# A change to a kernel

A Trainium2 kernel in raw Bass. Each change is traced through the code before it is run; then its result is given, and at the end why.

## The inputs

From the reference program:

~~~python
kernel_name = 'mk_macaron_d1_jaxref_r8_1d2403'
_drawn_inputs = setup_inputs
def setup_inputs(seed: int=0):
    np.random.seed(seed)
    _w = jnp.asarray
    def _L0_attn_setup():
        import jax, jax.numpy as jnp
        import numpy as np
        FP32_EPS = 1.1920929e-07
        def rms_norm(x):
            return x * jax.lax.rsqrt(jnp.mean(x * x, axis=-1, keepdims=True) + FP32_EPS)
        key = jax.random.key(seed)
        k1, k2, k3, k4 = jax.random.split(key, 4)
        n_embd, n_qkv = (128, 128)
        B, T = (4, 1024)
        def casted_init(k, out_f, in_f):
            s = 3.0 ** 0.5 * in_f ** (-0.5)
            return jax.random.uniform(k, (out_f, in_f), jnp.float32, -s, s)
        return {'x': jax.random.normal(k1, (B, T, n_embd), jnp.float32), 'w_qkv': casted_init(k2, 3 * n_qkv, n_embd), 'w_swiglu': casted_init(k3, 2 * n_embd, n_qkv), 'w_out': casted_init(k4, n_embd, n_embd)}
    _L0_attn_in = _L0_attn_setup()
    def _L0_ffn_setup():
        import jax, jax.numpy as jnp
        import numpy as np
        B, S, D, F, E, NS, K = (2, 128, 128, 512, 8, 8, 2)
        FS = F // NS
        key = jax.random.key(seed)
        ks = jax.random.split(key, 8)
        scale = 0.02
        return {'hidden_states': jax.random.normal(ks[0], (B, S, D), jnp.float32), 'gate_W': jax.random.normal(ks[1], (E, D), jnp.float32) * scale, 'w1_e': jax.random.normal(ks[2], (E, D, F), jnp.float32) * scale, 'w3_e': jax.random.normal(ks[3], (E, D, F), jnp.float32) * scale, 'w2_e': jax.random.normal(ks[4], (E, F, D), jnp.float32) * scale, 'w1_s': jax.random.normal(ks[5], (NS, D, FS), jnp.float32) * scale, 'w3_s': jax.random.normal(ks[6], (NS, D, FS), jnp.float32) * scale, 'w2_s': jax.random.normal(ks[7], (NS, FS, D), jnp.float32) * scale}
    _L0_ffn_in = _L0_ffn_setup()
    _d = {'L0_attn_x': _L0_attn_in['x'], 'L0_attn_w_qkv': _L0_attn_in['w_qkv'], 'L0_attn_w_swiglu': _L0_attn_in['w_swiglu'], 'L0_attn_w_out': _L0_attn_in['w_out'], 'L0_ffn_gate_W': _L0_ffn_in['gate_W'], 'L0_ffn_w1_e': _L0_ffn_in['w1_e'], 'L0_ffn_w3_e': _L0_ffn_in['w3_e'], 'L0_ffn_w2_e': _L0_ffn_in['w2_e'], 'L0_ffn_w1_s': _L0_ffn_in['w1_s'], 'L0_ffn_w3_s': _L0_ffn_in['w3_s'], 'L0_ffn_w2_s': _L0_ffn_in['w2_s']}
    _x0 = _d['L0_attn_x']
    _d['L0_attn_x'] = jax.random.normal(jax.random.fold_in(jax.random.key(seed), 1), (16, 256, 128), dtype=_x0.dtype)
    del _x0
    return _d
def setup_inputs(seed=0):
    import zlib
    import numpy as np
    out = dict(_drawn_inputs(seed))
    spreads = {}
    factors = {'L0_attn_w_qkv': 5.879,
     'L0_attn_w_swiglu': 5.195,
     'L0_attn_w_out': 5.105,
     'L0_ffn_gate_W': 8.0,
     'L0_ffn_w1_e': 8.0,
     'L0_ffn_w3_e': 8.0,
     'L0_ffn_w2_e': 8.0,
     'L0_ffn_w1_s': 8.0,
     'L0_ffn_w3_s': 8.0,
     'L0_ffn_w2_s': 8.0}
    for name, (base, spread) in spreads.items():
        noise = np.random.default_rng([zlib.crc32(name.encode()), seed]).standard_normal(out[name].shape)
        drawn = base * np.exp(spread * noise) if base else spread * noise
        out[name] = jnp.asarray(drawn.astype(out[name].dtype))
    for name, factor in factors.items():
        out[name] = (out[name] * factor).astype(out[name].dtype)
    return out
~~~

## The kernel

This version passes the check below. Parts that the changes do not touch are left out, as marked.

~~~python
import concourse.bass as bass
from concourse import mybir
from contextlib import ExitStack
P = 128
D = 128
NT = 4096
TILES = NT // P
E = 8
TOPK = 2
F = 512
FT = F // P
CH = 4
CHUNKS = TILES // CH
SEQ = 256
BATCHES = NT // SEQ
TB = SEQ // P
TILES_R = TOPK * NT // P + E
GT = 4
GROUPS = TILES_R // GT
RUN = TOPK * NT // P + E - 1
# ... lines 21 to 23 left out
BATCH = 4
DEEP = 4
BATCHES_P = TOPK * TILES // BATCH
# ... lines 27 to 30 left out
WCOLS = 1024
WPARTS = E * F // WCOLS
EARLY = ({c: 1 for c in range(5, CHUNKS + 1)}, {})
EARLY_LAG = 2
LOW_LAG = (4, CHUNKS)
TAKEN = [sum(e.values()) for e in EARLY]
# ... lines 37 to 50 left out
ACT_STAGES = [("tanh_g", 8), ("gate_results", 0), ("denominator", 6), ("copy_yT", 7), ("copy_anT", 4),
              ("weights", 5), ("squares", 4)]
PE_STAGES = [("cumulate", 6), ("transpose_y", 7), ("project", 9), ("transpose_xn", 4), ("qkv", 4),
             ("swiglu", 7)]
LN_STEPS = {}
for c in range(CHUNKS - 1):
    added = CH // TB * (c + 1) + dict(DVE_STAGES)["add_attention"]
    LN_STEPS.setdefault(max(BATCHES + max(c - 1, 0), added), []).append(c)
# ... lines 59 to 64 stand in the diff
i32 = mybir.dt.int32
ALU = mybir.AluOpType
ACT = mybir.ActivationFunctionType
X_AXIS = mybir.AxisListType.X
class Step:
    def __init__(self, r, u, unroll, first):
# ... lines 71 to 73 left out
    def of(cls, i, unroll):
        return cls(i // unroll, i % unroll, unroll, i)
# ... lines 76 to 79 left out
def pipelined(eng, stages, count, unroll, guard=2, at=None, straight=False):
    deepest = max(d for _, d in stages)
    head = count if straight else -(-(deepest + guard) // unroll) * unroll
    def static(k):
        if at and k in at:
            at[k]()
        for stage, d in stages:
            i = k - d
            if 0 <= i < count:
                stage(Step.of(i, unroll))
    for k in range(min(head, count)):
        static(k)
    if count > head:
        with eng.Fori(0, (count - head) // unroll) as r:
            for u in range(unroll):
                for stage, d in stages:
                    k = head + u - d
                    stage(Step(r + k // unroll, k % unroll, unroll, k))
    for k in range(count, count + deepest):
        static(k)
# ... lines 100 to 106 left out
def macaron(nc, x, w_qkvT, w_swigluT, w_outT, gateT, w1_e, w3_e, w2_e, w1_s, w3_s, w2_s, out):
    ctx = ExitStack()
    with ctx:
# ... lines 110 to 115 left out
        tokens = nc.dram_tensor("tokens", [NT, D], fp32, kind="Internal").ap()
        results = nc.dram_tensor("results", [(TOPK * TILES + TILES_R) * P, D], fp32, kind="Internal").ap()
# ... lines 118 to 127 left out
        W13H = sb("W13H", [P, 2, E * F], fp32r)
        memory = overlaid([("W13", [P, 2, E * F], fp32)], [("YF", [P, TOPK, TILES, D], fp32)],
                          [("W13L", [P, 2, E * F], fp32r)])
        W13, W13L, YF = memory["W13"], memory["W13L"], memory["YF"]
        W2 = sb("W2", [P, E * FT * D])
        W13SH = sb("W13SH", [P, 2, F], fp32r)
        memory = overlaid([("W13S", [P, 2, F], fp32)], [("W13SL", [P, 2, F], fp32r)])
        W13S, W13SL = memory["W13S"], memory["W13SL"]
        W2S = sb("W2S", [P, FT, D])
        GATE = sb("GATE", [P, P])
# ... lines 138 to 140 left out
        ident = sb("ident", [P, P])
        ones = sb("ones", [P, P])
        upto = sb("upto", [P, P])
        before = sb("before", [P, P], bf16)
        ones16 = sb("ones16", [P, P], bf16)
        rev_e = sb("rev_e", [P, E])
        not_first = sb("not_first", [P, E, TILES])
        tile_no = sb("tile_no", [P, TILES_R])
        own_row = sb("own_row", [P, TILES_R])
# ... lines 150 to 153 left out
        ln_stats = sb("ln_stats", [P, 2, CH, 6])
        ln_mv = sb("ln_mv", [P, 2, CH, 2])
        ln_var = sb("ln_var", [P, 2, CH])
        ln_rstd = sb("ln_rstd", [P, 2, CH])
# ... lines 158 to 161 left out
        chosen_rows = sb("chosen_rows", [P, E], bf16)
        tile_bits = sb("tile_bits", [P, 2, E], i32)
        ntile = sb("ntile", [P, E])
        tend = sb("tend", [P, E])
        tstart = sb("tstart", [P, E])
        base = sb("base", [P, E])
        tile_e = sb("tile_e", [P, TILES_R])
        w_off = sb("w_off", [P, TILES_R], i32)
        posf = sb("posf", [P, TOPK, TILES])
        pos = sb("pos", [P, TOPK, TILES], i32)
        pos_bits = sb("pos_bits", [P, 2, TOPK, TILES], i32)
        pos_part = sb("pos_part", [P, 2, TOPK * TILES])
        gates = sb("gates", [P, TOPK, TILES])
        found = sb("found", [P, TILES_R])
        spare = sb("spare", [P, TILES_R])
        source = sb("source", [P, TILES_R], i32)
        target = sb("target", [P, TILES_R], i32)
# ... lines 179 to 187 left out
        memory = overlaid(
            [("xTH", [P, 2, GT, P], fp32r), ("xTL", [P, 2, GT, P], fp32r)],
            [(name, [P, TILES, E], fp32) for name in ("logit", "prob", "cand", "onehot0", "onehot1", "pick")] +
            [(name, [P, E, TILES], fp32) for name in ("chosen", "cum")] +
            [("tile_cmp", [P, TILES_R, E], fp32)])
        xTH = memory["xTH"]
        xTL = memory["xTL"]
        logit = memory["logit"]
        prob = memory["prob"]
        cand = memory["cand"]
        onehot = [memory[f"onehot{k}"] for k in range(TOPK)]
# ... lines 199 to 202 left out
        memory = overlaid(
            [("hr", [P, 2, F], fp32),
             ("hT", [P, 2, FT, P], fp32),
             ("yout", [P, 2, GT, D], fp32)],
            [("XN", [P, TILES, D], fp32)])
        hr = memory["hr"]
        hT = memory["hT"]
# ... lines 210 to 222 stand in the diff
        in_tile = memory["in_tile"]
        pair = memory["pair"]
        memory = overlaid(
            [("xn", [P, 2, TB, D], fp32),
             ("anT", [P, 2, TB * P], fp32),
             ("sq", [P, 2, TB, D], bf16),
             ("wkv", [P, 2, TB, 2, D], fp32),
             ("tq", [P, 2, TB, D], fp32),
             ("den", [P, 2, TB, D], fp32),
             ("rec", [P, 2, TB, D], fp32),
             ("ysc", [P, 2, TB, D], fp32),
             ("ya", [P, 2, TB, D], fp32),
             ("yT", [P, 2, TB * P], fp32),
             ("tg", [P, 2, TB * P], fp32),
# ... lines 237 to 243 stand in the diff
        sq = memory["sq"]
        wkv = memory["wkv"]
        tq = memory["tq"]
        den = memory["den"]
        rec = memory["rec"]
        ysc = memory["ysc"]
        ya = memory["ya"]
        yT = memory["yT"]
        tg = memory["tg"]
        ag = memory["ag"]
# ... lines 254 to 260 stand in the diff
        psH = ps("psH", [P, 2, 512])
        psT = ps("psT", [P, 512])
        psY = ps("psY", [P, 512])
        x_in = [sem(f"x_in{c}") for c in range(CHUNKS)]
        small_in = sem("small_in")
        experts_in = sem("experts_in")
        attn_in = sem("attn_in")
# ... lines 268 to 276 left out
        xn_done = sem("xn_done")
        xnT_psum = sem("xnT_psum")
        xnT_done = sem("xnT_done")
        xnT_high = sem("xnT_high")
        xnT_split = sem("xnT_split")
        logits_done = sem("logits_done")
        logits_out = sem("logits_out")
# ... lines 284 to 340 left out
        kv_done = sem("kv_done")
# ... lines 342 to 352 left out
        at_added = sem("at_added")
        psQKV = [psG, psH]
        last_y = [psY, psT]
        block = ctx.enter_context(nc.Block())
        CONSTS = 13
        SHARED = CHUNKS * FT
        front = [chunks * FT for chunks in FRONT]
# ... lines 360 to 381 left out
        results_v = results[0:TOPK * NT, :].rearrange("(k i p) d -> p k i d", k=TOPK, p=P)
        @block.sync
        def _(sp):
            for c in range(CHUNKS):
                sp.dma_start(X[:, c * CH:(c + 1) * CH, :], x_v[:, c * CH:(c + 1) * CH, :]).then_inc(x_in[c], 16)
                if c == 1:
                    for dst, src in ((GATE[:, :], gateT), (W13S[:, 0, :], w1_s), (W13S[:, 1, :], w3_s),
# ... lines 389 to 394 left out
            for l in range(2):
                def keep_tokens(s):
                    sp.wait_ge(xn_done, s.i + (l * CHUNKS + 1))
                    chunk = bass.ds(s.i * CH, CH)
                    sp.dma_start(tokens_v[:, chunk, :], XN[:, chunk, :]).then_inc(tokens_out, 16)
# ... lines 400 to 427 left out
        def _(pool):
# ... lines 429 to 460 left out
            def add_routed(s):
# ... lines 462 to 465 left out
                if s.first == FRONT[0] * CH // TB:
                    pool.wait_ge(sh_added, CHUNKS)
                pool.tensor_tensor(xs, xs, Y[:, s.u % 4, 0, :, :], ALU.add).then_inc(add_link, 1)
                wait_apart(pool, add_link, s.i + 1)
                pool.tensor_tensor(xs, xs, Y[:, s.u % 4, 1, :, :], ALU.add).then_inc(routed_added, 1)
            for l in range(2):
                def low_xnT(s):
                    wait_apart(pool, xnT_high, s.i + (l * CHUNKS + 1))
                    chunk = bass.ds(s.i * CH * P, CH * P)
                    pool.tensor_tensor(XNTL[:, chunk], XNT[:, chunk], XNTH[:, chunk].bitcast(fp32), ALU.subtract)\
                        .then_inc(xnT_split, 1)
# ... lines 477 to 480 left out
                for c in range(CHUNKS + LOW_LAG[l]):
                    if c < CHUNKS and (l == 0 or c >= POOL_AHEAD):
                        scale_ln(l, Step.of(c, 2))
                    if l == 0 and c == 3:
                        low_shared()
                    if c >= LOW_LAG[l]:
                        low_xnT(Step.of(c - LOW_LAG[l], 2))
                if l == 0:
                    pool.wait_ge(experts_in, 48)
                    pool.wait_ge(tile_made, 1)
                    for j in range(2 * WPARTS):
                        w, cols = j % 2, bass.ds(j // 2 * WCOLS, WCOLS)
                        pool.tensor_copy(W13H[:, w, cols], W13[:, w, cols]).then_inc(w_high, 1)
                        pool.wait_ge(w_high, j + 1)
                        pool.tensor_tensor(W13L[:, w, cols], W13[:, w, cols],
                                           W13H[:, w, cols].bitcast(fp32), ALU.subtract).then_inc(w_split, 1)
                pool.wait_ge(tokens_out, 16 * CHUNKS * (l + 1))
                pool.wait_ge(table_done, l + 1)
                pool.wait_ge(u_full, shared_at(l, RING * FT - 1) + 1)
# ... lines 500 to 546 left out
                def qkv_rsqrt(s):
                    pool.wait_ge(ss_done, s.i + 1)
                    pool.wait_ge(rms_terms, s.i + 1)
                    if s.past(2):
                        pool.wait_ge(kv_done, s.i - 1)
# ... lines 552 to 557 left out
                if l == 0:
                    stages = {"qkv_rsqrt": qkv_rsqrt, "add_routed": add_routed, "residual": residual,
                              "at_rsqrt": at_rsqrt, "mean_square": mean_square}
                    def scale_ahead(chunks):
                        def run():
                            for c in chunks:
                                scale_ln(1, Step.of(c, 2))
                        return run
                    pipelined(pool, [(stages[n], d) for n, d in POOL_STAGES], BATCHES, 4, straight=True,
                              at={k: scale_ahead(chunks) for k, chunks in LN_STEPS.items() if k < POOL_END})
        @block.vector
        def _(dve):
# ... lines 570 to 573 left out
            TE = [P, TILES, E]
            ET = [P, E, TILES]
            def stats(l, s):
                if l == 0:
                    dve.wait_ge(x_in[s.i], 16)
                else:
                    dve.wait_ge(at_added, CH // TB * (s.i + 1))
                base = 2 * CHUNKS * l
                for t in range(CH):
                    i = dve.bn_stats(ln_stats[:, s.u % 2, t, :], X[:, s.i * CH + t, :])
                i.then_inc(ln_link, 1)
                dve.wait_ge(ln_link, base + 2 * s.i + 1)
                for t in range(CH):
# ... lines 587 to 591 left out
            def normalise(l, s):
                dve.wait_ge(ln_scaled, s.i + (l * CHUNKS + 1))
                for t in range(CH):
                    i = dve.tensor_scalar(XN[:, s.i * CH + t, :], X[:, s.i * CH + t, :],
                                          ln_mv[:, s.u % 2, t, 0:1], ln_rstd[:, s.u % 2, t:t + 1],
                                          ALU.subtract, ALU.mult)
                i.then_inc(xn_done, 1)
            for l in range(2):
                def gated(hidden, s, turn):
                    dve.wait_ge(silu_done, turn + 1)
                    dve.wait_ge(u_full, turn + 1)
                    dve.tensor_tensor(hidden, silu[:, s.u % 2, :], psU[:, s.u % 2, :], ALU.mult).then_inc(h_done, 1)
# ... lines 604 to 609 stand in the diff
                    xs = X[:, c * CH:(c + 1) * CH, :].rearrange("p t d -> p (t d)")
                    dve.scalar_tensor_tensor(xs, psH[:, c % 2, :], 0.25 / NS, xs, ALU.mult, ALU.add)\
                       .then_inc(sh_added, 1)
                done = [0]
                def shared_steps(n):
                    for _ in range(n):
                        k = done[0]
                        done[0] += 1
                        if k < front[l]:
                            gated_shared(Step.of(k, 2 * FT))
                        if k >= 6 and k % FT == 6 % FT and k // FT <= FRONT[l]:
                            add_shared(k // FT - 1)
                for c in range(CHUNKS + 1 + EARLY_LAG):
                    if c < CHUNKS and (l == 0 or c >= LN_AHEAD):
                        stats(l, Step.of(c, 2))
                    if 0 < c <= CHUNKS and (l == 0 or c >= LN_AHEAD):
                        normalise(l, Step.of(c - 1, 2))
                    if l == 0:
                        shared_steps(EARLY[l].get(c - EARLY_LAG, 0))
# ... lines 629 to 636 left out
                dve.wait_ge(logits_out, CHUNKS * (l + 1))
                route.then(dve.tensor_reduce(row_a[:, :], logit[:, :, :], X_AXIS, ALU.max))
                dve.tensor_tensor(cand[:, :, :], logit[:, :, :], wide(row_a[:, :], TE), ALU.subtract)\
# ... lines 640 to 643 left out
                route.then(dve.scalar_tensor_tensor(logit[:, :, :], onehot[0][:, :, :], LEAST, cand[:, :, :],
                                                    ALU.mult, ALU.add))
                dve.tensor_reduce(second[:, :], logit[:, :, :], X_AXIS, ALU.max).then_inc(second_found, 1)
                dve.wait_ge(second_found, l + 1)
                route.then(dve.tensor_tensor(logit[:, :, :], logit[:, :, :], wide(second[:, :], TE), ALU.subtract))
                shared_steps(1)
                first_of(1, logit[:, :, :])
# ... lines 651 to 660 left out
                def slots_of():
                    flat = "p e i -> p (e i)"
                    dve.wait_ge(ranked, l + 1)
                    route.then(dve.tensor_scalar(tile_bits[:, 0, :], psY[:, E:2 * E], float(P - 1), None, ALU.add))
# ... lines 665 to 667 left out
                    route.then(dve.tensor_tensor_scan(tend[:, :], ones[:, 0:E], ntile[:, :], 0.0,
                                                      ALU.mult, ALU.add))
                    route.then(dve.tensor_tensor(tstart[:, :], tend[:, :], ntile[:, :], ALU.subtract))
                    dve.scalar_tensor_tensor(base[:, :], tstart[:, :], float(P), psY[:, 0:E], ALU.mult, ALU.add)\
# ... lines 672 to 679 left out
                    for k in range(TOPK):
                        route.then(dve.tensor_tensor(pick[:, :, :], cum[:, :, :].rearrange("p e i -> p i e"),
                                                     onehot[k][:, :, :], ALU.mult))
                        route.then(dve.tensor_reduce(posf[:, k, :], pick[:, :, :], X_AXIS, ALU.add))
                    route.then(dve.tensor_copy(pos[:, :, :], posf[:, :, :]))
                    dve.tensor_scalar(pos_bits[:, 0, :, :], pos[:, :, :], P - 1, None, ALU.bitwise_and)
                    route.then(dve.tensor_scalar(pos_bits[:, 1, :, :], pos[:, :, :], P.bit_length() - 1, None,
                                                 ALU.logical_shift_right))
                    route.then(dve.tensor_copy(pos_part[:, :, :],
# ... lines 689 to 694 stand in the diff
                    cmp3 = [P, BATCH, TILES_R]
                    dve.tensor_tensor(in_tile[:, b % DEEP, :, :], column[:, 0:TILES_R].unsqueeze(1).to_broadcast(cmp3),
                                      wide(pos_part[:, 1, at], cmp3), ALU.is_equal).then_inc(tile_made, 1)
                    for m in range(BATCH):
                        i = dve.tensor_scalar(at_place[:, b % DEEP, m, :], column[:, :],
                                              pos_part[:, 0, b * BATCH + m:b * BATCH + m + 1], None, ALU.is_equal)
                    i.then_inc(place_made, 1)
                def experts():
                    cmp3 = [P, TILES_R, E]
# ... lines 704 to 706 left out
                    dve.tensor_scalar(w_off[:, :], tile_e[:, :], float(E - 1), float(F),
                                      ALU.min, ALU.mult).then_inc(w_off_done, 1)
                def table():
                    dve.wait_ge(batch_used, BATCHES_P * (l + 1))
                    place, rest = psT[:, 0:TILES_R], psT[:, TILES_R:2 * TILES_R]
# ... lines 712 to 718 left out
                    route.then(dve.tensor_scalar(spare[:, :], found[:, :], float(NT + P) - 0.5, float(-NT),
# ... lines 720 to 734 left out
                taken = 0
                for k in range(SHARED):
                    if k == front[l] + 6 % FT:
                        copy_xT(Step.of(0, 2 * GT))
                    if k == done[0]:
                        shared_steps(1)
                    for _ in range(PLAN[l].get(k, 0)):
                        batch(taken)
                        taken += 1
# ... lines 744 to 756 left out
                def copy_y(s):
# ... lines 758 to 766 left out
                    dve.tensor_copy(yout[:, par, :, :].rearrange("p t d -> p (t d)"), psY[:, :]).then_inc(y_done, 1)
                pipelined(dve, [(gated_routed, 2), (copy_y, 4), (copy_xT_later, 0)], RUN, 2 * GT,
                          straight=True)
                if l == 1:
                    halves = [(c, k) for c in DVE_CHUNKS for k in range(TOPK)]
                    added = [0]
                    def add_half():
                        c, k = halves[added[0]]
                        if k == 0:
                            dve.wait_ge(yf_in[c], 16 * TOPK)
                        elif k > 0:
                            dve.wait_ge(last_link, (added[0] + 1) // 2)
                        if c >= FRONT[1] and (k == TOPK - 1 or c < CHUNKS - 1):
                            dve.wait_ge(sh_added, CHUNKS + c + 1)
                        added[0] += 1
                        for t in range(c * CH, (c + 1) * CH):
                            i = dve.scalar_tensor_tensor(X[:, t, :], YF[:, k, t, :], gates[:, k, t:t + 1], X[:, t, :],
                                                         ALU.mult, ALU.add)
                        i.then_inc(last_link if k < TOPK - 1 else last_added, 1)
                    def add_sums(n):
                        dve.wait_ge(last_summed, n + 1)
                        chunk = slice(PE_CHUNKS[n] * CH, (PE_CHUNKS[n] + 1) * CH)
                        xs = X[:, chunk, :].rearrange("p t d -> p (t d)")
                        dve.tensor_tensor(xs, xs, last_y[n % 2][:, :], ALU.add).then_inc(last_added_sums, 1)
                    for k in range(front[1], SHARED):
                        gated_shared(Step.of(k, 2 * FT))
                        if k % FT == 6 % FT and k // FT > FRONT[1]:
                            add_shared(k // FT - 1)
# ... lines 795 to 806 left out
                for k in range(front[0], SHARED):
                    gated_shared(Step.of(k, 2 * FT))
# ... lines 809 to 837 left out
                def weigh_v(s):
                    dve.wait_ge(w_done, s.i + 1)
                    for t in range(TB):
                        i = dve.scalar_tensor_tensor(wkv[:, s.u, t, 1, :], psQKV[s.u][:, t, 2 * D:3 * D],
                                                     at_fac[:, s.u, 2, t:t + 1], wkv[:, s.u, t, 0, :],
                                                     ALU.mult, ALU.mult)
                    i.then_inc(kv_done, 1)
# ... lines 845 to 868 left out
                def add_attention(s):
# ... lines 870 to 872 left out
                    dve.scalar_tensor_tensor(xs, psY[:, 0:TB * D], 0.5, xs, ALU.mult, ALU.add)\
                       .then_inc(at_added, 1)
                stages = {"weigh_v": weigh_v, "gate_u": gate_u, "add_attention": add_attention,
                          "at_normalise": at_normalise, "at_statistics": at_statistics, "attend": attend,
                          "at_aggregate": at_aggregate, "invert": invert, "scale_q": scale_q, "gate_g": gate_g}
                def ln_ahead(chunks):
                    def run():
                        for c in chunks:
                            stats(1, Step.of(c, 2))
                            if c > 0:
                                normalise(1, Step.of(c - 1, 2))
                    return run
                pipelined(dve, [(stages[n], d) for n, d in DVE_STAGES], BATCHES, 2, straight=True,
                          at={k: ln_ahead(chunks) for k, chunks in LN_STEPS.items()})
        @block.scalar
        def _(act):
            act.wait_ge(consts, CONSTS)
            for l in range(2):
                def copy_xnT(s):
                    act.wait_ge(xnT_psum, s.i + (CHUNKS * l + 1))
                    act.activation(XNT[:, bass.ds(s.i * CH * P, CH * P)], psH[:, s.u, :], ACT.Copy)\
                       .then_inc(xnT_done, 1)
                def copy_logits(s):
                    act.wait_ge(logits_done, s.i + (CHUNKS * l + 1))
                    act.activation(logit[:, bass.ds(s.i * CH, CH), :],
                                   psY[:, :].rearrange("p (t e) -> p t e", t=CH)[:, :, 0:E], ACT.Copy)\
                       .then_inc(logits_out, 1)
                def high_xnT(s):
                    act.wait_ge(logits_done, s.i + (CHUNKS * l + 1))
                    chunk = bass.ds(s.i * CH * P, CH * P)
                    act.activation(XNTH[:, chunk], XNT[:, chunk], ACT.Copy).then_inc(xnT_high, 1)
                if l == 0:
                    act.wait_ge(small_in, 64)
                    act.activation(W13SH[:, :, :], W13S[:, :, :], ACT.Copy).then_inc(ws_high, 1)
                def silu_of(s, turn):
# ... lines 908 to 910 left out
                    act.activation(silu[:, s.u % 2, :], psG[:, s.u % 2, :], ACT.Silu).then_inc(silu_done, 1)
                def silu_shared(k):
                    silu_of(Step.of(k, 2), shared_at(l, k))
                def pairs(b):
                    act.wait_ge(tile_made, BATCHES_P * l + b + 1)
                    if b >= DEEP:
                        act.wait_ge(batch_used, BATCHES_P * l + b - DEEP + 1)
                    act.activation(pair[:, b % DEEP, :, 0, :], in_tile[:, b % DEEP, :, :], ACT.Copy,
                                   scale=partition[:, 0:1])
                    for m in range(BATCH):
                        i = act.activation(pair[:, b % DEEP, m, 1, :], in_tile[:, b % DEEP, m, :], ACT.Copy,
# ... lines 922 to 938 stand in the diff
                act.activation(second_exp[:, :], second[:, :], ACT.Exp).then_inc(expd, 1)
                batches = 0
                for k in range(taken + 1, SHARED):
                    if k < front[l]:
                        silu_shared(k)
                    for _ in range(PLAN[l].get(k - 1, 0)):
                        pairs(batches)
                        batches += 1
                def copy_hT(s):
                    act.wait_ge(hT_psum, s.i + (RUN * l + 1))
                    act.activation(hT[:, s.u % 2, :, :].rearrange("p j c -> p (j c)"), psH[:, s.u % 2, :],
                                   ACT.Copy).then_inc(hT_done, 1)
                def silu_routed(s):
# ... lines 952 to 954 left out
                    act.activation(silu[:, s.u % 2, :], psG[:, s.u % 2, :], ACT.Silu).then_inc(silu_done, 1)
                pipelined(act, [(silu_routed, 0), (copy_hT, 1)], RUN, 2, straight=True)
                for k in range(front[l], SHARED):
                    silu_shared(k)
                    if l == 1 and k >= SCALE_STEP:
                        n, half = divmod(k - SCALE_STEP, TOPK)
                        if n < len(PE_CHUNKS):
                            act.wait_ge(yf_in[PE_CHUNKS[n]], 16 * TOPK)
                            for t in range(PE_CHUNKS[n] * CH, (PE_CHUNKS[n] + 1) * CH):
                                i = act.activation(YF[:, half, t, :], YF[:, half, t, :], ACT.Copy,
# ... lines 965 to 968 left out
                def gate_results(s):
                    act.wait_ge(y_in[s.u % 4], 16 * TOPK * (s.over(4) + 1))
                    for k in range(TOPK):
                        for t in range(TB):
                            ys = Y[:, s.u % 4, k, t, :]
                            i = act.activation(ys, ys, ACT.Copy, scale=gates[:, k, bass.ds(s.i * TB + t, 1)])
                    i.then_inc(y_scaled, 1)
                def copy_anT(s):
# ... lines 977 to 979 left out
                    act.activation(anT[:, s.u % 2, :], psT[:, 0:TB * P], ACT.Copy).then_inc(anT_done, 1)
                def squares(s):
# ... lines 982 to 984 left out
                    for a in range(2):
                        for t in range(TB):
                            i = act.activation(sq[:, a, t, :], psQKV[s.u % 2][:, t, a * D:(a + 1) * D], ACT.Square,
                                               scale=(2 - a) / D ** 0.5, accum_out=qk_ss[:, s.u % 2, a, t:t + 1])
                    i.then_inc(ss_done, 1)
                def weights(s):
# ... lines 991 to 993 left out
                    for t in range(TB):
                        act.activation(wkv[:, s.u % 2, t, 0, :], psQKV[s.u % 2][:, t, D:2 * D], ACT.Exp,
                                       scale=at_fac[:, s.u % 2, 1, t:t + 1])
                    for t in range(TB):
                        i = act.activation(tq[:, s.u % 2, t, :], psQKV[s.u % 2][:, t, 0:D], ACT.Tanh,
                                           scale=at_fac[:, s.u % 2, 0, t:t + 1])
                    i.then_inc(w_done, 1)
                def denominator(s):
# ... lines 1002 to 1005 left out
                    act.activation(den[:, s.u % 2, :, :], sums[:, :, 0, :], ACT.Copy, scale=2.0, bias=2e-6)\
                       .then_inc(den_done, 1)
                def copy_yT(s):
                    act.wait_ge(yT_psum, s.i + 1)
                    if s.past(2):
                        act.wait_ge(uv_psum, s.i - 1)
                    act.activation(yT[:, s.u % 2, :], psT[:, TB * P:2 * TB * P], ACT.Copy).then_inc(yT_done, 1)
                def tanh_g(s):
                    act.wait_ge(uv_psum, s.i + 1)
# ... lines 1015 to 1021 stand in the diff
            pe.wait_ge(small_in, 64)
            def product(out, a_high, a_low, b_high, b_low):
                pe.matmul(out, a_high, b_high, start=True, stop=False)
                pe.matmul(out, a_high, b_low, start=False, stop=False)
                return pe.matmul(out, a_low, b_high, start=False, stop=True)
            entries = {}
            def table_entry(l, s):
                key = (l, s.first, isinstance(s.r, int))
                if key not in entries:
                    entries[key] = pe.value_load(w_off[0:1, bass.ds(s.i, 1)], min_val=0, max_val=(E - 1) * F)
                return entries[key]
            for l in range(2):
                def in_shared(s):
                    f = s.u % FT
                    if l == 0 and s.i == 0:
                        pe.wait_ge(ws_split, 1)
                    if f == 0:
                        pe.wait_ge(xnT_split, s.over(FT) + (CHUNKS * l + 1))
                    chunk = bass.ds(s.over(FT) * CH * P, CH * P)
                    tile = slice(f * P, (f + 1) * P)
                    turn = shared_at(l, s.i)
                    if s.past(2):
                        pe.wait_ge(silu_done, turn - 1)
                    product(psG[:, s.u % 2, :], W13SH[:, 0, tile], W13SL[:, 0, tile], XNTH[:, chunk], XNTL[:, chunk])\
                        .then_inc(g_full, 1)
                    if s.past(2):
                        pe.wait_ge(h_done, turn - 1)
                    product(psU[:, s.u % 2, :], W13SH[:, 1, tile], W13SL[:, 1, tile], XNTH[:, chunk], XNTL[:, chunk])\
                        .then_inc(u_full, 1)
# ... lines 1051 to 1057 stand in the diff
                            pe.wait_ge(xnT_done, CHUNKS * l + c - 1)
# ... lines 1059 to 1065 stand in the diff
                        for t in range(CH):
                            tok = ((c - 1) * CH + t) * P
                            i = pe.matmul(psY[:, t * P:(t + 1) * P], XNT[:, tok:tok + P], GATE[:, :],
                                          start=True, stop=True)
                        i.then_inc(logits_done, 1)
                    for _ in range(EARLY[l].get(c, 0)):
                        in_shared(Step.of(taken, 2 * FT))
                        taken += 1
                def out_shared(s):
                    if s.u % FT:
                        return
                    c, par = s.over(FT), s.u // FT
                    pe.wait_ge(h_done, shared_at(l, s.i) + FT)
                    if s.past(2 * FT):
                        pe.wait_ge(sh_added, c + (CHUNKS * l - 1))
                    for t in range(CH):
                        for f in range(FT):
                            i = pe.matmul(psH[:, par, t * D:(t + 1) * D], hs[:, par, f, t * P:(t + 1) * P],
                                          W2S[:, f, :], start=(f == 0), stop=(f == FT - 1))
                    i.then_inc(sh_full, 1)
                def rank():
                    pe.wait_ge(picked, l + 1)
                    pe.matmul(psY[:, 0:E], before[:, :], chosen_rows[:, :], start=True, stop=True)
                    pe.matmul(psY[:, E:2 * E], ones16[:, :], chosen_rows[:, :], start=True, stop=True)\
                      .then_inc(ranked, 1)
                def batch(b):
                    pe.wait_ge(place_made, BATCHES_P * l + b + 1)
                    pe.wait_ge(pair_made, BATCHES_P * l + b + 1)
                    for m in range(BATCH):
                        i = pe.matmul(psT[:, 0:2 * TILES_R], at_place[:, b % DEEP, m, :],
                                      pair[:, b % DEEP, m, :, :].rearrange("p a j -> p (a j)"),
                                      start=(b + m == 0), stop=(b == BATCHES_P - 1 and m == BATCH - 1))
                    i.then_inc(batch_used, 1)
                def transpose_rows(s):
# ... lines 1100 to 1103 left out
                    for t in range(min(GT, RUN - g * GT)):
                        i = pe.transpose(psT[:, t * P:(t + 1) * P], rows[:, g % RING, t, :], ident[:, :])
                    i.then_inc(xT_psum, 1)
                batches = 0
                for k in range(taken, SHARED + 1):
                    for _ in range(PLAN[l].get(k - PLAN_LAG, 0)):
                        batch(batches)
                        batches += 1
                    if k < front[l]:
                        in_shared(Step.of(k, 2 * FT))
                    if k == front[l] + 1:
                        transpose_rows(Step.of(0, 2 * GT))
                    if 5 <= k < front[l] + 5:
                        out_shared(Step.of(k - 5, 2 * FT))
# ... lines 1118 to 1123 left out
                def in_routed(s):
                    par = s.u // GT
                    high, low = xTH[:, par, s.u % GT, :], xTL[:, par, s.u % GT, :]
                    cols = bass.ds(table_entry(l, s), F)
# ... lines 1128 to 1131 left out
                    product(psG[:, s.u % 2, :], high, low, W13H[:, 0, cols], W13L[:, 0, cols]).then_inc(g_full, 1)
                    if s.i < 2:
                        pe.wait_ge(h_done, s.i + (first_routed[l] - 1))
                    product(psU[:, s.u % 2, :], high, low, W13H[:, 1, cols], W13L[:, 1, cols]).then_inc(u_full, 1)
# ... lines 1136 to 1138 left out
                def transpose_h(s):
                    pe.wait_ge(h_done, s.i + (first_routed[l] + 1))
                    for f in range(FT):
                        i = pe.transpose(psH[:, s.u % 2, f * P:(f + 1) * P], hr[:, s.u % 2, f * P:(f + 1) * P],
                                         ident[:, :])
                    i.then_inc(hT_psum, 1)
                def out_routed(s):
                    at = table_entry(l, s)
# ... lines 1147 to 1150 left out
                    into = psY
# ... lines 1152 to 1155 left out
                    for f in range(FT):
                        i = pe.matmul(into[:, t * D:(t + 1) * D], hT[:, s.u % 2, f, :],
                                      W2[:, bass.ds(at + f * D, D)], start=(f == 0), stop=(f == FT - 1))
# ... lines 1159 to 1161 left out
                def look_up(s):
                    at = table_entry(l, s)
                    for half in range(2):
                        pe.lower_ap(W13H[:, half, bass.ds(at, F)])
                        pe.lower_ap(W13L[:, half, bass.ds(at, F)])
                    for f in range(FT):
                        pe.lower_ap(W2[:, bass.ds(at + f * D, D)])
                pipelined(pe, [(in_routed, 2), (look_up, 1), (transpose_h, 3), (out_routed, 4), (transpose_later, 0)],
                          RUN, 2 * GT, at={3: last_read}, straight=True)
                def sum_results(n):
                    pe.wait_ge(last_scaled, TOPK * (n + 1))
# ... lines 1173 to 1176 left out
                    chunk = slice(PE_CHUNKS[n] * CH, (PE_CHUNKS[n] + 1) * CH)
                    for k in range(TOPK):
                        i = pe.matmul(last_y[n % 2][:, :], ident[:, :],
                                      YF[:, k, chunk, :].rearrange("p t d -> p (t d)"),
                                      start=(k == 0), stop=(k == TOPK - 1))
                    i.then_inc(last_summed, 1)
                for k in range(front[l], SHARED + 2):
                    if k < SHARED:
                        in_shared(Step.of(k, 2 * FT))
                    if k >= front[l] + 5:
                        out_shared(Step.of(k - 5, 2 * FT))
# ... lines 1188 to 1192 left out
                order = [n for n, _ in PE_STAGES]
                lag = dict(PE_STAGES)
                apart = lag["transpose_y"] - lag["transpose_xn"]
                y_first = order.index("transpose_y") < order.index("transpose_xn")
                def transpose_xn(s):
# ... lines 1198 to 1203 left out
                    for t in range(TB):
                        i = pe.transpose(psT[:, t * P:(t + 1) * P], xn[:, s.u, t, :], ident[:, :])
                    i.then_inc(anT_psum, 1)
                def qkv(s):
                    pe.wait_ge(anT_done, s.i + 1)
                    if s.past(2):
                        pe.wait_ge(kv_done, s.i - 1)
                    for t in range(TB):
                        i = pe.matmul(psQKV[s.u][:, t, 0:3 * D], anT[:, s.u, t * P:(t + 1) * P], WQKV[:, :],
                                      start=True, stop=True)
                    i.then_inc(qkv_psum, 1)
                def cumulate(s):
                    pe.wait_ge(kv_done, s.i + 1)
# ... lines 1217 to 1223 left out
                def transpose_y(s):
                    pe.wait_ge(ya_done, s.i + 1)
                    issued = s.i + ((0 if y_first else 1) + apart)
                    if isinstance(issued, int):
                        issued = min(issued, BATCHES)
# ... lines 1229 to 1231 left out
                    for t in range(TB):
                        i = pe.transpose(psT[:, (TB + t) * P:(TB + t + 1) * P], ya[:, s.u, t, :], ident[:, :])
# ... lines 1234 to 1242 left out
                def project(s):
                    pe.wait_ge(ha_done, s.i + 1)
                    if s.past(1):
                        pe.wait_ge(at_added, s.i)
                    for t in range(TB):
                        i = pe.matmul(psY[:, t * D:(t + 1) * D], ha[:, s.u, t * P:(t + 1) * P], WOUT[:, :],
                                      start=True, stop=True)
# ... lines 1250 to 1256 stand in the diff
    import numpy as np
    import concourse.bacc as bacc
    from concourse.bass_utils import run_bass_kernel_spmd
    def lay(a):
        return np.ascontiguousarray(a)
    x = np.asarray(L0_attn_x)
    gateT = np.zeros((D, P), np.float32)
    gateT[:, :E] = np.asarray(L0_ffn_gate_W).T
    w1, w3, w2 = (np.asarray(a) for a in (L0_ffn_w1_e, L0_ffn_w3_e, L0_ffn_w2_e))
    arrays = {
        "x": lay(x.reshape(NT, D)),
# ... lines 1268 to 1271 left out
        "w1_e": lay(w1.transpose(1, 0, 2).reshape(D, E * F)),
        "w3_e": lay(w3.transpose(1, 0, 2).reshape(D, E * F)),
        "w2_e": lay(w2.reshape(E, FT, P, D).transpose(2, 0, 1, 3).reshape(P, E * FT * D)),
        "w1_s": lay(np.asarray(L0_ffn_w1_s).transpose(1, 0, 2).reshape(D, F)),
        "w3_s": lay(np.asarray(L0_ffn_w3_s).transpose(1, 0, 2).reshape(D, F)),
        "w2_s": lay(np.asarray(L0_ffn_w2_s).reshape(F, D)),
# ... lines 1278 to 1280 left out
    out = nc.dram_tensor("out", [NT, D], fp32, kind="ExternalOutput").ap()
# ... lines 1282 to 1284 left out
~~~

## The check

Each version is built for the chip and then run in the instruction-level simulator with its race detector on. The run must end, and the outputs must be finite and agree with the reference within bounds. A version can fail by a data race, a semaphore race, a deadlock, NaN or inf, wrong values, a read of memory that it has not written, or a refusal by the build. The simulator fills memory that was never written with NaN and refuses most reads of bytes that still belong to an earlier tile. The race detector takes semaphore waits and drains, with what follows from them, as order. Queue order serves between TensorE's matmuls and transposes, except in the row-tile case below; on another engine it does not order a compute instruction's write after an earlier compute instruction's read, whatever the distance. It also counts as data races, when nothing orders them, two engines on one PSUM bank and 32-partition quadrant, reads included; two matmuls from different row tiles of one tiling mode into one bank and quadrant; and two Pool instructions in which different Q7 cores both read or both write the same 16 partitions, the cores being counted from each operand's start partition. A wait on an engine's compute instruction covers its earlier compute instructions. Most reads of SBUF or PSUM bytes last written under another tensor's name are refused, padding included.

## Change 1, to the kernel above

~~~diff
--- before.py
+++ after.py
@@ -59,6 +59,12 @@
 POOL_END = BATCHES + max(lag for _, lag in POOL_STAGES)
 POOL_AHEAD = sum(len(chunks) for k, chunks in LN_STEPS.items() if k < POOL_END)
 LN_AHEAD = sum(len(chunks) for chunks in LN_STEPS.values())
+TURNED_STEP = {k + 1: c - 1 for k, chunks in LN_STEPS.items() for c in chunks if c > 0}
+LOGITS_STEP = {k + 1: c for k, c in TURNED_STEP.items()}
+TURNED = len(TURNED_STEP)
+PE_END = BATCHES + max(lag for _, lag in PE_STAGES)
+SCORED = sum(k < PE_END for k in LOGITS_STEP)
+SCORE_COLS = 64
 fp32 = mybir.dt.float32
 fp32r = mybir.dt.float32r
 bf16 = mybir.dt.bfloat16
@@ -210,13 +216,14 @@
         yout = memory["yout"]
         XN = memory["XN"]
         memory = overlaid(
-            [("Y", [P, 4, TOPK, TB, D], fp32)],
+            [("Y", [P, 4, TOPK, TB, D], fp32), ("XNT", [P, NT], fp32)],
             [("hs", [P, 2, FT, CH * P], fp32),
-             ("silu", [P, 2, F], fp32),
              ("at_place", [P, DEEP, BATCH, P], bf16),
              ("in_tile", [P, DEEP, BATCH, TILES_R], bf16),
-             ("pair", [P, DEEP, BATCH, 2, TILES_R], bf16)])
+             ("pair", [P, DEEP, BATCH, 2, TILES_R], bf16),
+             ("silu", [P, 2, F], fp32)])
         Y = memory["Y"]
+        XNT = memory["XNT"]
         hs = memory["hs"]
         silu = memory["silu"]
         at_place = memory["at_place"]
@@ -237,7 +244,6 @@
              ("ag", [P, 2, TB * P], fp32),
              ("ha", [P, 2, TB * P], fp32)],
             [("rows", [P, RING, GT, D], fp32)],
-            [("XNT", [P, NT], fp32)],
             [("XNTL", [P, NT], fp32r), ("XNTH", [P, NT], fp32r)])
         xn = memory["xn"]
         anT = memory["anT"]
@@ -254,7 +260,6 @@
         ha = memory["ha"]
         XNTH = memory["XNTH"]
         XNTL = memory["XNTL"]
-        XNT = memory["XNT"]
         rows = memory["rows"]
         psG = ps("psG", [P, 2, 512])
         psU = ps("psU", [P, 2, 512])
@@ -604,6 +609,8 @@
                 def gated_shared(s):
                     if s.past(2 * FT) and s.u % FT == 0:
                         dve.wait_ge(sh_full, s.over(FT) + (CHUNKS * l - 1))
+                    if s.i == FT:
+                        dve.wait_ge(xnT_split, CHUNKS * l + CHUNKS // 2)
                     gated(hs[:, s.u // FT, s.u % FT, :], s, shared_at(l, s.i))
                 def add_shared(c):
                     dve.wait_ge(sh_full, c + (CHUNKS * l + 1))
@@ -689,6 +696,8 @@
                                                pos_bits[:, :, :, :].rearrange("p a k i -> p a (k i)")))
                 def batch(b):
                     at = slice(b * BATCH, (b + 1) * BATCH)
+                    if b == 0:
+                        dve.wait_ge(xnT_split, CHUNKS * (l + 1))
                     if b >= DEEP:
                         dve.wait_ge(pair_made, BATCHES_P * l + b - DEEP + 1)
                         dve.wait_ge(batch_used, BATCHES_P * l + b - DEEP + 1)
@@ -922,17 +931,31 @@
                                            scale=float(b * BATCH + m + 1))
                     i.then_inc(pair_made, 1)
                 taken = 0
-                for c in range(CHUNKS + 2):
-                    if c < CHUNKS:
-                        copy_xnT(Step.of(c, 2))
-                    if 1 <= c <= CHUNKS:
-                        copy_logits(Step.of(c - 1, 2))
-                    if c >= 2:
-                        high_xnT(Step.of(c - 2, 2))
-                    for _ in range(EARLY[l].get(c, 0)):
-                        silu_shared(taken)
-                        taken += 1
-                silu_shared(taken)
+                if l == 0:
+                    for c in range(CHUNKS + 2):
+                        if c < CHUNKS:
+                            copy_xnT(Step.of(c, 2))
+                        if 1 <= c <= CHUNKS:
+                            copy_logits(Step.of(c - 1, 2))
+                        if c >= 2:
+                            high_xnT(Step.of(c - 2, 2))
+                        for _ in range(EARLY[l].get(c, 0)):
+                            silu_shared(taken)
+                            taken += 1
+                    silu_shared(taken)
+                else:
+                    high = 0
+                    for c in range(TURNED, CHUNKS + 1):
+                        if c < CHUNKS:
+                            copy_xnT(Step.of(c, 2))
+                        if c > SCORED:
+                            copy_logits(Step.of(c - 1, 2))
+                        act.wait_ge(at_added, BATCHES)
+                        high_xnT(Step.of(high, 2))
+                        high += 1
+                    silu_shared(taken)
+                    for c in range(high, CHUNKS):
+                        high_xnT(Step.of(c, 2))
                 act.wait_ge(second_found, l + 1)
                 act.wait_ge(shifted, l + 1)
                 act.activation(prob[:, :, :], cand[:, :, :], ACT.Exp)
@@ -1015,7 +1038,29 @@
                     act.activation(tg[:, s.u % 2, :], psU[:, 1, 256:512], ACT.Tanh, scale=0.5).then_inc(tg_done, 1)
                 stages = {"copy_yT": copy_yT, "tanh_g": tanh_g, "weights": weights, "copy_anT": copy_anT,
                           "squares": squares, "denominator": denominator, "gate_results": gate_results}
-                pipelined(act, [(stages[n], d) for n, d in ACT_STAGES], BATCHES, 4, straight=True)
+                def copy_turned(c):
+                    act.wait_ge(xnT_psum, CHUNKS + c + 1)
+                    for h in range(2):
+                        cols = slice((c * CH + 2 * h) * P, (c * CH + 2 * h + 2) * P)
+                        i = act.activation(XNT[:, cols].rearrange("p (t c) -> p t c", t=2),
+                                           psQKV[h][:, :, 3 * D:3 * D + P], ACT.Copy)
+                    i.then_inc(xnT_done, 1)
+                def copy_scores(c):
+                    act.wait_ge(logits_done, CHUNKS + c + 1)
+                    act.activation(logit[:, c * CH:(c + 1) * CH, :],
+                                   psY[:, TB * D:].rearrange("p (t e) -> p t e", t=CH)[:, :, 0:E], ACT.Copy)\
+                       .then_inc(logits_out, 1)
+                def ahead(k):
+                    def run():
+                        if k in LOGITS_STEP:
+                            copy_scores(LOGITS_STEP[k])
+                        if k in TURNED_STEP:
+                            copy_turned(TURNED_STEP[k])
+                    return run
+                pipelined(act, [(stages[n], d) for n, d in ACT_STAGES], BATCHES, 4, straight=True,
+                          at={k: ahead(k) for k in range(PE_END)})
+                for k in range(BATCHES + max(d for _, d in ACT_STAGES), PE_END):
+                    ahead(k)()
         @block.tensor
         def _(pe):
             pe.wait_ge(consts, CONSTS)
@@ -1051,7 +1096,7 @@
                 taken = 0
                 if l == 1:
                     pe.wait_ge(at_added, BATCHES)
-                for c in range(CHUNKS + 1):
+                for c in range(TURNED if l else 0, CHUNKS + 1):
                     if c < CHUNKS:
                         pe.wait_ge(xn_done, CHUNKS * l + c + 1)
                         if c >= 2:
@@ -1059,7 +1104,7 @@
                         for t in range(CH):
                             i = pe.transpose(psH[:, c % 2, t * P:(t + 1) * P], XN[:, c * CH + t, :], ident[:, :])
                         i.then_inc(xnT_psum, 1)
-                    if c > 0:
+                    if c > (SCORED if l else 0):
                         pe.wait_ge(xnT_done, CHUNKS * l + c)
                         if c > 1:
                             pe.wait_ge(logits_out, CHUNKS * l + c - 1)
@@ -1250,7 +1295,31 @@
                     i.then_inc(at_psum, 1)
                 stages = {"project": project, "transpose_y": transpose_y, "swiglu": swiglu, "cumulate": cumulate,
                           "transpose_xn": transpose_xn, "qkv": qkv}
-                pipelined(pe, [(stages[n], d) for n, d in PE_STAGES], BATCHES, 2, straight=True)
+                def turn_chunk(c):
+                    pe.wait_ge(xn_done, CHUNKS + c + 1)
+                    if c > 0:
+                        pe.wait_ge(xnT_done, CHUNKS + c)
+                    for t in range(CH):
+                        i = pe.transpose(psQKV[t // 2][:, t % 2, 3 * D:3 * D + P], XN[:, c * CH + t, :], ident[:, :])
+                    i.then_inc(xnT_psum, 1)
+                def score_chunk(c):
+                    pe.wait_ge(xnT_done, CHUNKS + c + 1)
+                    if c > 0:
+                        pe.wait_ge(logits_out, CHUNKS + c)
+                    for t in range(CH):
+                        tok = (c * CH + t) * P
+                        i = pe.matmul(psY[:, TB * D + t * SCORE_COLS:TB * D + (t + 1) * SCORE_COLS], XNT[:, tok:tok + P],
+                                      GATE[:, 0:SCORE_COLS], start=True, stop=True)
+                    i.then_inc(logits_done, 1)
+                def ahead(k):
+                    def run():
+                        if k in LOGITS_STEP:
+                            score_chunk(LOGITS_STEP[k])
+                        if k in TURNED_STEP:
+                            turn_chunk(TURNED_STEP[k])
+                    return run
+                pipelined(pe, [(stages[n], d) for n, d in PE_STAGES], BATCHES, 2, straight=True,
+                          at={k: ahead(k) for k in range(PE_END)})
 _INS = ["x", "w_qkvT", "w_swigluT", "w_outT", "gateT", "w1_e", "w3_e", "w2_e", "w1_s", "w3_s", "w2_s"]
 def kernel(L0_attn_x, L0_attn_w_qkv, L0_attn_w_swiglu, L0_attn_w_out, L0_ffn_gate_W, L0_ffn_w1_e,
            L0_ffn_w3_e, L0_ffn_w2_e, L0_ffn_w1_s, L0_ffn_w3_s, L0_ffn_w2_s):
~~~

### Trace

1. The hunks in order.
 - Constants: `TURNED_STEP`, `LOGITS_STEP`, `TURNED`, `PE_END`, `SCORED`, `SCORE_COLS`.
 - SBUF overlay: `XNT` moves behind `Y`, and `silu` moves behind `pair`.
 - The `XNT` alternative leaves the attention overlay, and its handle moves.
 - `gated_shared` gains a wait on `xnT_split` at item 4.
 - DVE `batch(0)` waits for all splits of its layer.
 - ACT's opening loop splits by layer. Layer 1 starts at `TURNED`, copies logits only past `SCORED`, and interleaves `high_xnT`.
 - ACT attention pipeline: `copy_turned` reads psG/psH columns 384:512, `copy_scores` reads psY 256:512. One tail loop is added.
 - PE opening loop for l=1 starts at `TURNED`, with logits past `SCORED`.
 - PE attention pipeline: `turn_chunk` writes psG/psH, `score_chunk` writes psY.

2. Space. Y is 4*2*2*128*4 = 8192 B and XNT is 16384 B, so XNT spans 8192..24576. The other side has hs 0..16384, at_place to 20480, in_tile to 22784 (16*72*2 = 2304), pair to 27392, silu to 31488. The larger side is still 31488 B. The attention overlay is still at least 32768 B through XNTL and XNTH. There is no growth.

3. Does a new overlap lose XNT data? hs[1] covers 8192..16384, which is chunks 0..3 at 2048 B each. Its first write is item 4, behind `dve.wait_ge(xnT_split, CHUNKS * l + CHUNKS // 2)`. Split c follows high c through `xnT_high`, and high c waits for `logits_done` c+1. So PE, ACT and Pool readers of chunks 0..3 are all covered. at_place, in_tile and pair lie over chunks 4..7, and `batch(0)` waits for 8(l+1). ACT's `pairs` waits for `tile_made`, which inherits that order. silu starts at 27392, clear of XNT. All closed.

4. Can the new waits deadlock? At l=0 Pool issues all eight `low_xnT` before `pool.wait_ge(tile_made, 1)`, so `batch(0)` gets its count of 8. At l=1 Pool runs its lows after the remaining scales, and ACT issues `silu_shared(0)` between highs. in_shared(0) needs `xnT_split` 9, which needs only high(0), already issued. The remaining highs precede ACT's `second_found` wait. No cycle.

5. Step tables. BATCHES = 16 and CHUNKS = 8. The depth of `add_attention` is in left-out lines. For any depth up to 12, LN_STEPS[16] begins with chunks 0 and 1. With depth 9 the keys are 16, 16, 17, 18, 19, 21, 23, giving TURNED_STEP {17:0, 18:1, 19:2, 20:3, 22:4, 24:5} and LOGITS_STEP {18:0, 19:1, 20:2, 21:3, 23:4, 25:5}. PE_END = 16+9 = 25, TURNED = 6, SCORED = 5. Layer 1 then starts at c=6: it turns chunk 6 and scores chunk 5, since 6 > 5. Counts: xnT_psum 6+2 = 8, logits 5+3 = 8. ACT's own pipeline ends at 16+8 = 24, and its tail runs step 24 for chunk 5. The counts match. With depth 10 the last turn would be at step 25, outside `range(PE_END)`; the printed lines do not settle that depth.

6. Layer 1 ACT loop, c = 6, 7, 8: copies 6, 7; logits 5, 6, 7; highs 0, 1, 2, then 3..7 afterwards. high(2) waits for `logits_done` 11, long met. XNTH overlays the attention buffers, hence `act.wait_ge(at_added, BATCHES)`, which covers the last projection and its inputs. This closes.

7. Operands. `psQKV[h][:, :, 3 * D:3 * D + P]` is [P,2,128] of fp32, columns 384:512 of the two banks of psG or psH. qkv uses 0:384, so no data is overwritten. GATE[:, 0:64] includes the eight real columns. The score outputs occupy 256:512 of psY. Every product starts and stops in one matmul, so clearing written-bits over the bank harms no open sum there.

8. Disjoint columns still share banks. What holds PE back before turn_chunk(0)? At PE step 17, before that step's stages, it executes
 `pe.wait_ge(xn_done, CHUNKS + c + 1)`, i.e. 9, and for c=0 nothing else. It then transposes into psG banks 0 and 1 and psH banks 0 and 1.
 The PE work just before is step 16, where qkv (depth 4) ran batch 12 into psG (12 % 2 = 0). Its wait was kv_done >= 11. The readers of batch 12 are ACT `squares`, `activation(sq..., psQKV[s.u % 2][:, t, ...])` at ACT step 16; `weights` at ACT step 17; and DVE `weigh_v`, whose kv_done becomes 13.

9. Could xn_done = 9 imply those reads? It comes from DVE's `normalise(1, 0)`, run by `ln_ahead` at the head of DVE step 16. It needs Pool's scale for chunk 0 and the DVE's own stats. squares(12) cannot start before `qkv_psum` 13, and nothing printed makes DVE's step-16 head wait for it. The later PE stage at step 16, `swiglu` for batch 9, can take in ACT's copy_yT(9). That stands before `squares` in ACT_STAGES, so it does not cover squares(12) either. Next, kv_done >= 12 is awaited only by qkv(13), which comes after turn_chunk(0). So even batch 11 in psH has no printed guard at the turn.

10. Do semaphores between PE and ACT help afterwards? ACT's `copy_turned(0)` waits for `xnT_psum`, which orders the copy after the turn, but not the turn after squares(12), weights(12) or weigh_v(12). The PSUM page of the Trainium skill says two engines must be kept apart per bank and quadrant, not per address. A PE write at 384:512 beside an ACT read at 0:256 of psG is therefore a conflict. The same shape returns at step 18 with batch 13 in psH and at step 19 with batch 14 in psG.

11. psY: score_chunk(0) at step 18 waits for `xnT_done` 9 only. project(8), issued at step 17, is read by DVE `psY[:, 0:TB * D]`. qkv(13) in between may carry an order through at_normalise(13), depending on the left-out DVE depths, so this one is open. DVE's add of the next batches has the same question.

12. Weighing. The SBUF moves are guarded and the chunk counts close at depth 9. The turn into psG and psH lacks a wait for the readers of the batch just projected, and that is met first, at step 17. The depth-10 hang is only possible. The forecast is a data race on a PSUM bank: PE transpose against ACT or DVE reads of q, k and v.

Verdict before the run: it fails with a data race (chance of passing: 17 in 100).

### Result

The version failed with a data race.

~~~text
PsumBankConflict: PSUM bank conflict (core 0): PE WRITE(psH) and the earlier Activation READ(psH) both use PSUM bank 4, partitions 0-31, and nothing orders them: the earlier instruction is Activation instruction #483 and engine PE is only synchronized with Activation instructions through #480.
Prior Instruction I-4664 : ACT Activation out=[dt.float32@tq_set+256:[[512, 128], [1, 128]]] in=[dt.float32@psH_set:[[1024, 128], [1, 128]], 0, dt.float32@at_fac_set+6:[[12, 128], [1, 1]], 0] func=ActivationFunctionType.Tanh 
Current Instruction I-10561 :  PE Matmult out=[dt.float32@psH_set+384:[[1024, 128], [1, 128]]] in=[dt.float32@ident_set:[[128, 128], [1, 128]], dt.float32@XN_set+256:[[4096, 128], [1, 128]]] start_tensor_calc=True stop_tensor_calc=True is_transpose=True tile_size=(128, 128) tile_position=(0, 0) 
~~~

## Trying a fix

Step 9 found this. The PE transpose from `XN_set+256` is tile 2 of `turn_chunk(0)`, into psH bank 4; Activation #483 is batch 11's Tanh. Waiting for the newest batch would deadlock against ACT's order, so turns must follow the last `qkv`. Psum handovers at psY and layer 1's start need waits too.

~~~diff
--- before.py
+++ after.py
@@ -60,8 +60,10 @@
 POOL_AHEAD = sum(len(chunks) for k, chunks in LN_STEPS.items() if k < POOL_END)
 LN_AHEAD = sum(len(chunks) for chunks in LN_STEPS.values())
-TURNED_STEP = {k + 1: c - 1 for k, chunks in LN_STEPS.items() for c in chunks if c > 0}
+PE_END = BATCHES + max(lag for _, lag in PE_STAGES)
+QKV_END = BATCHES + dict(PE_STAGES)["qkv"]
+TURNED_STEP = {max(k + 1, QKV_END + c): c - 1 for k, chunks in LN_STEPS.items() for c in chunks
+               if c > 0 and max(k + 1, QKV_END + c) < PE_END}
 LOGITS_STEP = {k + 1: c for k, c in TURNED_STEP.items()}
 TURNED = len(TURNED_STEP)
-PE_END = BATCHES + max(lag for _, lag in PE_STAGES)
 SCORED = sum(k < PE_END for k in LOGITS_STEP)
 SCORE_COLS = 64
@@ -1059,6 +1061,6 @@
                     return run
                 pipelined(act, [(stages[n], d) for n, d in ACT_STAGES], BATCHES, 4, straight=True,
-                          at={k: ahead(k) for k in range(PE_END)})
-                for k in range(BATCHES + max(d for _, d in ACT_STAGES), PE_END):
+                          at={k + 1: ahead(k) for k in range(PE_END)})
+                for k in range(BATCHES + max(d for _, d in ACT_STAGES) - 1, PE_END):
                     ahead(k)()
         @block.tensor
@@ -1101,5 +1103,5 @@
                         pe.wait_ge(xn_done, CHUNKS * l + c + 1)
                         if c >= 2:
-                            pe.wait_ge(xnT_done, CHUNKS * l + c - 1)
+                            pe.wait_ge(xnT_done, CHUNKS * l + c - (1 if l == 0 or c > TURNED else 0))
                         for t in range(CH):
                             i = pe.transpose(psH[:, c % 2, t * P:(t + 1) * P], XN[:, c * CH + t, :], ident[:, :])
@@ -1288,4 +1290,7 @@
                 def project(s):
                     pe.wait_ge(ha_done, s.i + 1)
+                    scored = LOGITS_STEP.get(s.i + lag["project"])
+                    if scored is not None:
+                        pe.wait_ge(logits_out, CHUNKS + scored + 1)
                     if s.past(1):
                         pe.wait_ge(at_added, s.i)
@@ -1298,4 +1303,5 @@
                 def turn_chunk(c):
                     pe.wait_ge(xn_done, CHUNKS + c + 1)
+                    pe.wait_ge(kv_done, BATCHES)
                     if c > 0:
                         pe.wait_ge(xnT_done, CHUNKS + c)
@@ -1315,4 +1321,5 @@
                     def run():
                         if k in LOGITS_STEP:
+                            pe.wait_ge(at_added, min(k - lag["project"], BATCHES))
                             score_chunk(LOGITS_STEP[k])
                         if k in TURNED_STEP:
~~~

Turns 0 to 3 run at steps 21 to 24, after `kv_done` 16, which `cumulate(15)` awaits anyway. Scores wait for every issued projection's add, the next projection waits for the score copy, and layer 1 starts at chunk 4 after copy 3. Counts still reach 8. ACT copies after each step's stages, so they should not hold back `tanh_g`. The risk is an order in the left-out DVE or Pool lines, or a fault hidden in the moved overlays. Chance of passing: 77 in 100.

The patched version passed the check.

The run confirms the repair as a whole (it was not run on a chip); the psY and layer-1 waits were not tested alone. It cures the fault: `kv_done` 16 covers the ACT and DVE readers. "turns must follow the last `qkv`" is too strong: with PE's turn between `transpose_xn` and `qkv` and ACT's copy between `weights` and `squares`, an earlier turn might do, given a wait for that copy before `qkv` (not tried). At depth 9, guessed from left-out lines, turns ahead fall from six to four and scores from five to three.

## Why change 1 failed

The PSUM page sets the rule, and the message applies it: two engines are kept apart per bank and quadrant, whatever the columns. Before the change, `qkv` was guarded by `kv_done` for the batch that last used its pair, and layer 1's transposes by `pe.wait_ge(at_added, BATCHES)`. A chip could be harmed (not run): the page reports `PSUM_COLLISION`, with wrong data in colliding reads, when the accesses overlap.

The trace in hindsight. The forecast before the run was right. Steps 8 and 9 decided it: no wait before the turn covers batches 11 and 12. Step 9 is false in "awaited only by qkv(13)": `cumulate(11)`, at PE step 17, also waits for `kv_done` 12 (s.i + 1). It too comes after the turn, so the conclusion stands.

The result settles that psH lacks an order; the message does not show the psG pair with batch 12. Step 5 assumed depth 9 for `add_attention`, from left-out lines. Its depth-10 hang stays unsettled; the patched version counts in `TURNED` only turns below `PE_END`, so a turn past the cut-off goes to layer 1's loop.

Step 11's psY doubt also stays open: the patched version adds waits there, but no run tried it without them. Steps 5 and 6 did not look at the handover into layer 1, where chunk 6 is turned into psH behind `xnT_done` 13, which does not count the copy of chunk 5 out of psH. The patched version waits for that copy, again not tested alone.

To carry over. When work is slipped into unused columns of a PSUM bank inside a pipeline, list every other engine still reading or writing that bank in the same quadrants for the batches in flight, and find the wait that covers the latest access of each; disjoint columns give no protection.
